# Block base broadcast kept in PSUM, and the end of the edge loop rescheduled: wait depth, flush points and output timing

A Trainium2 kernel in Tile, reviewed for correctness before it was run.

## The reference

~~~python
import numpy as np
import jax
import jax.numpy as jnp
def _softmax(x, axis=-1):
    return jax.nn.softmax(x, axis=axis)
def _gelu(x):
    return jax.nn.gelu(x, approximate=True)
def _silu(x):
    return jax.nn.silu(x)
def _sigmoid(x):
    return jax.nn.sigmoid(x)
def _layernorm(x, axis=-1, eps=1e-05):
    m = jnp.mean(x, axis=axis, keepdims=True)
    v = jnp.var(x, axis=axis, keepdims=True)
    return (x - m) / jnp.sqrt(v + eps)
def _scatter_add(tgt, idx, src, axis=0):
    return tgt.at[idx].add(src)
def _segment_sum(src, seg, n):
    return jax.ops.segment_sum(src, seg, n)
kernel_name = 'mk_gnn_resnorm_d1_gnn_r8_23a17b'
def setup_inputs(seed: int=0):
    np.random.seed(seed)
    _w = jnp.asarray
    def _rec_inputs():
        import jax
        import jax.numpy as jnp
        _gk = jax.random.key(seed)
        x = -0.000202 + 1 * jax.random.normal(jax.random.fold_in(_gk, 1), (12500, 160), jnp.float32)
        src = jax.random.randint(jax.random.fold_in(_gk, 2), (400000,), 0, 12500, jnp.int32)
        dst = jax.random.randint(jax.random.fold_in(_gk, 3), (400000,), 0, 12500, jnp.int32)
        _o = jnp.argsort(dst, stable=True)
        src = src[_o]
        dst = dst[_o]
        edge_attr_4 = 0.0012443 + 1.0001 * jax.random.normal(jax.random.fold_in(_gk, 12), (400000, 4), jnp.float32)
        edge_attr_64 = 0.000127647 + 1.00004 * jax.random.normal(jax.random.fold_in(_gk, 13), (400000, 64), jnp.float32)
        node_vec1 = jax.random.uniform(jax.random.fold_in(_gk, 14), (12500, 1), jnp.float32, 0.0, 1)
        return (x, src, dst, edge_attr_4, edge_attr_64, node_vec1)
    x, src, dst, edge_attr_4, edge_attr_64, node_vec1 = _rec_inputs()
    def _L0_gnn_setup():
        import jax, jax.numpy as jnp
        import numpy as np
        N, E = (5000, 80000)
        S_IN, V_IN = (64, 32)
        S_MID, V_MID = (96, 128)
        S_OUT, V_OUT = (96, 32)
        R = 64
        FC_HID = 64
        W_NUMEL = 64 + 64 + 32 + 32 + 32
        NUM_NEIGHBORS = 16.0
        def _inv(d):
            return 1.0 / jnp.sqrt(jnp.float32(d))
        def _forward(node_features, node_attr, edge_attr, edge_scalars, lin1_ws, lin1_wv, fc_w1, fc_w2, sc_ws, sc_wv, lin2_ws, lin2_wv, edge_src, edge_dst):
            n = node_features.shape[0]
            s = node_features[:, :S_IN]
            v = node_features[:, S_IN:].reshape(n, V_IN, 3)
            a = node_attr
            sc_s = s @ sc_ws * a * _inv(S_IN)
            sc_v = jnp.einsum('nci,cd->ndi', v, sc_wv) * a[:, :, None] * _inv(V_IN)
            h_s = s @ lin1_ws * a * _inv(S_IN)
            h_v = jnp.einsum('nci,cd->ndi', v, lin1_wv) * a[:, :, None] * _inv(V_IN)
            hid = jax.nn.silu(edge_scalars @ fc_w1 * _inv(R))
            w = hid @ fc_w2 * _inv(FC_HID)
            w1, w2, w3, w4, w5 = jnp.split(w, [64, 128, 160, 192], axis=-1)
            es = h_s[edge_src]
            ev = h_v[edge_src]
            e0 = edge_attr[:, :1]
            e1 = edge_attr[:, 1:4]
            m_s1 = w1 * es * e0
            m_s2 = w4 * jnp.einsum('eci,ei->ec', ev, e1) * _inv(3)
            m_v1 = (w2 * es)[:, :, None] * e1[:, None, :]
            m_v2 = w3[:, :, None] * ev * e0[:, :, None]
            m_v3 = w5[:, :, None] * jnp.cross(ev, e1[:, None, :]) * _inv(2)
            mid_s = jnp.concatenate([m_s1, m_s2], axis=-1)
            mid_v = jnp.concatenate([m_v1, m_v2, m_v3], axis=1)
            inv_nn = 1.0 / jnp.sqrt(jnp.float32(NUM_NEIGHBORS))
            agg_s = jax.ops.segment_sum(mid_s, edge_dst, num_segments=n) * inv_nn
            agg_v = jax.ops.segment_sum(mid_v, edge_dst, num_segments=n) * inv_nn
            o_s = agg_s @ lin2_ws * a * _inv(S_MID)
            o_v = jnp.einsum('nci,cd->ndi', agg_v, lin2_wv) * a[:, :, None] * _inv(V_MID)
            pre_s = sc_s + o_s
            pre_v = sc_v + o_v
            scalars = jax.nn.silu(pre_s[:, :64])
            gates = jax.nn.sigmoid(pre_s[:, 64:96])
            gated = gates[:, :, None] * pre_v
            return jnp.concatenate([scalars, gated.reshape(n, 3 * V_OUT)], axis=-1)
        key = jax.random.key(seed)
        ks = jax.random.split(key, 13)
        return {'node_features': jax.random.normal(ks[0], (N, S_IN + 3 * V_IN), jnp.float32), 'node_attr': jnp.ones((N, 1), jnp.float32), 'edge_src': jax.random.randint(ks[1], (E,), 0, N), 'edge_dst': jax.random.randint(ks[2], (E,), 0, N), 'edge_attr': jax.random.normal(ks[3], (E, 4), jnp.float32), 'edge_scalars': jax.random.normal(ks[4], (E, R), jnp.float32), 'lin1_ws': jax.random.normal(ks[5], (S_IN, S_IN), jnp.float32), 'lin1_wv': jax.random.normal(ks[6], (V_IN, V_IN), jnp.float32), 'fc_w1': jax.random.normal(ks[7], (R, FC_HID), jnp.float32), 'fc_w2': jax.random.normal(ks[8], (FC_HID, W_NUMEL), jnp.float32), 'sc_ws': jax.random.normal(ks[9], (S_IN, S_OUT), jnp.float32), 'sc_wv': jax.random.normal(ks[10], (V_IN, V_OUT), jnp.float32), 'lin2_ws': jax.random.normal(ks[11], (S_MID, S_OUT), jnp.float32), 'lin2_wv': jax.random.normal(ks[12], (V_MID, V_OUT), jnp.float32)}
    _L0_gnn_all = _L0_gnn_setup()
    _L0_gnn_in = {k: v for k, v in _L0_gnn_all.items() if k in ('lin1_ws', 'lin1_wv', 'fc_w1', 'fc_w2', 'sc_ws', 'sc_wv', 'lin2_ws', 'lin2_wv')}
    del _L0_gnn_all
    return {'x': x, 'src': src, 'dst': dst, 'edge_attr_4': edge_attr_4, 'edge_attr_64': edge_attr_64, 'node_vec1': node_vec1, 'L0_gnn_lin1_ws': _L0_gnn_in['lin1_ws'], 'L0_gnn_lin1_wv': _L0_gnn_in['lin1_wv'], 'L0_gnn_fc_w1': _L0_gnn_in['fc_w1'], 'L0_gnn_fc_w2': _L0_gnn_in['fc_w2'], 'L0_gnn_sc_ws': _L0_gnn_in['sc_ws'], 'L0_gnn_sc_wv': _L0_gnn_in['sc_wv'], 'L0_gnn_lin2_ws': _L0_gnn_in['lin2_ws'], 'L0_gnn_lin2_wv': _L0_gnn_in['lin2_wv']}
def reference(x, src, dst, edge_attr_4, edge_attr_64, node_vec1, L0_gnn_lin1_ws, L0_gnn_lin1_wv, L0_gnn_fc_w1, L0_gnn_fc_w2, L0_gnn_sc_ws, L0_gnn_sc_wv, L0_gnn_lin2_ws, L0_gnn_lin2_wv):
    import jax
    import jax.numpy as jnp
    def _L0_gnn_ref(node_features, node_attr, edge_src, edge_dst, edge_attr, edge_scalars, lin1_ws, lin1_wv, fc_w1, fc_w2, sc_ws, sc_wv, lin2_ws, lin2_wv):
        import jax, jax.numpy as jnp
        import numpy as np
        N, E = (5000, 80000)
        S_IN, V_IN = (64, 32)
        S_MID, V_MID = (96, 128)
        S_OUT, V_OUT = (96, 32)
        R = 64
        FC_HID = 64
        W_NUMEL = 64 + 64 + 32 + 32 + 32
        NUM_NEIGHBORS = 16.0
        def _inv(d):
            return 1.0 / jnp.sqrt(jnp.float32(d))
        def _forward(node_features, node_attr, edge_attr, edge_scalars, lin1_ws, lin1_wv, fc_w1, fc_w2, sc_ws, sc_wv, lin2_ws, lin2_wv, edge_src, edge_dst):
            n = node_features.shape[0]
            s = node_features[:, :S_IN]
            v = node_features[:, S_IN:].reshape(n, V_IN, 3)
            a = node_attr
            sc_s = s @ sc_ws * a * _inv(S_IN)
            sc_v = jnp.einsum('nci,cd->ndi', v, sc_wv) * a[:, :, None] * _inv(V_IN)
            h_s = s @ lin1_ws * a * _inv(S_IN)
            h_v = jnp.einsum('nci,cd->ndi', v, lin1_wv) * a[:, :, None] * _inv(V_IN)
            hid = jax.nn.silu(edge_scalars @ fc_w1 * _inv(R))
            w = hid @ fc_w2 * _inv(FC_HID)
            w1, w2, w3, w4, w5 = jnp.split(w, [64, 128, 160, 192], axis=-1)
            es = h_s[edge_src]
            ev = h_v[edge_src]
            e0 = edge_attr[:, :1]
            e1 = edge_attr[:, 1:4]
            m_s1 = w1 * es * e0
            m_s2 = w4 * jnp.einsum('eci,ei->ec', ev, e1) * _inv(3)
            m_v1 = (w2 * es)[:, :, None] * e1[:, None, :]
            m_v2 = w3[:, :, None] * ev * e0[:, :, None]
            m_v3 = w5[:, :, None] * jnp.cross(ev, e1[:, None, :]) * _inv(2)
            mid_s = jnp.concatenate([m_s1, m_s2], axis=-1)
            mid_v = jnp.concatenate([m_v1, m_v2, m_v3], axis=1)
            inv_nn = 1.0 / jnp.sqrt(jnp.float32(NUM_NEIGHBORS))
            agg_s = jax.ops.segment_sum(mid_s, edge_dst, num_segments=n) * inv_nn
            agg_v = jax.ops.segment_sum(mid_v, edge_dst, num_segments=n) * inv_nn
            o_s = agg_s @ lin2_ws * a * _inv(S_MID)
            o_v = jnp.einsum('nci,cd->ndi', agg_v, lin2_wv) * a[:, :, None] * _inv(V_MID)
            pre_s = sc_s + o_s
            pre_v = sc_v + o_v
            scalars = jax.nn.silu(pre_s[:, :64])
            gates = jax.nn.sigmoid(pre_s[:, 64:96])
            gated = gates[:, :, None] * pre_v
            return jnp.concatenate([scalars, gated.reshape(n, 3 * V_OUT)], axis=-1)
        return _forward(node_features, node_attr, edge_attr, edge_scalars, lin1_ws, lin1_wv, fc_w1, fc_w2, sc_ws, sc_wv, lin2_ws, lin2_wv, edge_src, edge_dst)
    x = _layernorm(x + _L0_gnn_ref(x, node_vec1, src, dst, edge_attr_4, edge_attr_64, L0_gnn_lin1_ws, L0_gnn_lin1_wv, L0_gnn_fc_w1, L0_gnn_fc_w2, L0_gnn_sc_ws, L0_gnn_sc_wv, L0_gnn_lin2_ws, L0_gnn_lin2_wv), axis=-1)
    return x
_drawn_inputs = setup_inputs
def setup_inputs(seed=0):
    import zlib
    import numpy as np
    out = dict(_drawn_inputs(seed))
    spreads = {}
    factors = {}
    for name, (base, spread) in spreads.items():
        noise = np.random.default_rng([zlib.crc32(name.encode()), seed]).standard_normal(out[name].shape)
        drawn = base * np.exp(spread * noise) if base else spread * noise
        out[name] = jnp.asarray(drawn.astype(out[name].dtype))
    for name, factor in factors.items():
        out[name] = (out[name] * factor).astype(out[name].dtype)
    return out
~~~

## The kernel before

This version passed the check below.

~~~python
import math
from contextlib import ExitStack
import concourse.bass as bass
import concourse.tile as tile
from concourse import mybir
from concourse.bass import ds
from concourse.masks import make_identity
from concourse._compat import with_exitstack
F32 = mybir.dt.float32
I32 = mybir.dt.int32
I16 = mybir.dt.int16
BF16 = mybir.dt.bfloat16
AF = mybir.ActivationFunctionType
OP = mybir.AluOpType
AX = mybir.AxisListType
ENG = mybir.EngineType
PSUM = bass.MemoryType.PSUM
P = 128
S = 64
V = 32
V3 = 3 * V
D = S + V3
TB = 5
BG = 25
EG = BG * TB * P
BT = 3
EB = BT * P
W = 16
Q = 4
KB = 4
SIDE = KB * BT
CT = 2 * SIDE
AHEAD = 3 * CT
NF = 4
MARGIN = 128
NO = 16
NWT = 224
NPR = 2 * S + 3 * V3
ROWS = 4 * W
CYC = [(i, (i + 1) % 3, (i + 2) % 3) for i in range(3)]
PIECE = {k: n for n, k in enumerate(
    ("w2a", "w2b", "D0", "D1", "D2", "C0", "C1", "C2", "w1a", "w1b", "B0", "B1", "B2"))}
@with_exitstack
def gnn_kernel(
    ctx: ExitStack,
    tc: tile.TileContext,
    x,
    xs_t,
    xv_t,
    attr,
    src,
    dst,
    dst_b,
    ea,
    es_t,
    lin1_ws,
    lin1_wv,
    fc_w1,
    fc_w2,
    sc_ws,
    sc_wv,
    lin2_ws,
    lin2_wv,
    out,
):
    nc = tc.nc
    N = x.shape[0]
    NT = attr.shape[1]
    NP = NT * P
    G = src.shape[0]
    GT = src.shape[2]
    TT = G * GT
    NB = -(-TT // BT)
    RATE = round(N / NB)
    assert NP >= N - 1 + W
    consts = ctx.enter_context(tc.tile_pool(name="consts", bufs=1))
    dram = ctx.enter_context(tc.tile_pool(name="dram", bufs=1, space=bass.MemoryType.DRAM))
    h_tab = dram.tile([N, D], F32, name="h_tab")
    bounds = dram.tile([1, NB], I32, name="bounds")
    of_tile = dram.tile([1, NB * BT], I32, name="of_tile")
    least = dram.tile([1, 1], I32, name="least")
    in_order = ctx.enter_context(ExitStack())
    in_order.enter_context(tc.manual_schedule(
        engines={ENG.PE, ENG.DVE, ENG.Activation, ENG.Pool, ENG.SP}))
    rel = consts.tile([P, TT], I16, name="rel")
    rows = consts.tile([1, NB], I32, name="rows")
    early = consts.tile([1, 1], F32, name="early")
    zero = consts.tile([P, 1], F32, name="zero")
    nc.vector.memset(zero, 0.0)
    ones = consts.tile([1, P], F32, name="ones")
    nc.vector.memset(ones, 1.0)
    again = consts.tile([1, 1], I32, name="again")
    redo = consts.tile([1, 1], I32, name="redo")
    loads = ctx.enter_context(tc.tile_pool(name="loads", bufs=2))
    ends = ctx.enter_context(ExitStack())
    ends_pool = ends.enter_context(tc.tile_pool(name="ends", bufs=1))
    def quads(halves):
        out = []
        for t in range(0, max(halves), 2):
            out.append([(half, u) for u in range(t, t + 2) for half in range(2) if u < halves[half]])
        return out
    chunks = [(c, (SIDE, SIDE)) for c in range(0, TT - CT + 1, CT)]
    left = len(chunks) * CT
    if left < TT:
        assert BT <= TT - left < 2 * BT
        chunks.append((left, (BT, TT - left - BT)))
    def tile_of(c, half, u):
        t0, halves = chunks[c]
        return t0 + half * halves[0] + u
    steps = []
    for c, (_, halves) in enumerate(chunks):
        for i, slots in enumerate(quads(halves)):
            steps.append((c, i, [(tile_of(c, half, u), half, u) for half, u in slots]))
    slot_of = {}
    for _, _, tiles in steps:
        for t, _, _ in tiles:
            slot_of[t] = len(slot_of)
    aheads = {}
    def ahead(t):
        a0 = t // AHEAD * AHEAD
        if a0 not in aheads:
            n = min(AHEAD, TT - a0)
            idx = loads.tile([P, AHEAD], I32, name="idx")
            eat = loads.tile([P, AHEAD, 4], F32, name="eat")
            k = 0
            while k < n:
                g, u = divmod(a0 + k, GT)
                m = min(n - k, GT - u)
                nc.sync.dma_start(idx[:, k:k + m], src[g][:, u:u + m])
                nc.sync.dma_start(eat[:, k:k + m].rearrange("p t k -> p (t k)"),
                                  ea[g].rearrange("p t k -> p (t k)")[:, 4 * u:4 * (u + m)])
                k += m
            aheads[a0] = a0, idx, eat
        return aheads[a0]
    def index(t):
        a0, idx, _ = ahead(t)
        return idx[:, t - a0:t - a0 + 1]
    def by_slots(out, of, n, f):
        m = n // CT
        for u in range(SIDE if m else 0):
            o, i = out[:, 2 * u:2 * u + 1], of[:, u:u + 1]
            f(bass.AP(tensor=o.tensor, offset=o.offset,
                      ap=[o.ap[0], [CT * o.ap[1][0], m], [o.ap[1][0], 2], *o.ap[2:]]),
              bass.AP(tensor=i.tensor, offset=i.offset,
                      ap=[i.ap[0], [CT * i.ap[1][0], m], [SIDE * i.ap[1][0], 2], *i.ap[2:]]),
              u // BT, m)
        return m * CT
    def blocks_of(j):
        c, k = divmod(j, KB)
        n = -(-chunks[c][1][0] // BT)
        return 2 * KB * c + k, 2 * KB * c + n + k
    def in_pairs(a):
        return a.rearrange("o (c k h) -> o h c k", k=KB, h=2)
    ess = {}
    def load_chunk(c, queue=nc.sync):
        if c in ess:
            return
        t0, halves = chunks[c]
        es = ess[c] = loads.tile([2 * S, SIDE * P], F32, name="es")
        for half, n in enumerate(halves):
            to = es[half * S:(half + 1) * S]
            e0 = (t0 + half * halves[0]) * P
            queue.dma_start(to[:, :n * P], es_t[:, e0:e0 + n * P])
    ident = consts.tile([P, P], F32, name="ident")
    make_identity(nc, ident)
    iota_i = consts.tile([P, W], I32, name="iota_i")
    nc.gpsimd.iota(iota_i, pattern=[[1, W]], base=0, channel_multiplier=0)
    eps = consts.tile([P, 1], F32, name="eps")
    nc.vector.memset(eps, 1e-5)
    w1 = consts.tile([2 * S, 2 * S], F32, name="w1")
    nc.vector.memset(w1, 0.0)
    w2 = consts.tile([2 * S, 2, NWT], F32, name="w2")
    nc.vector.memset(w2, 0.0)
    l2 = consts.tile([P, 11, V3], F32, name="l2")
    nc.vector.memset(l2, 0.0)
    share = ends_pool.tile([1, NB], I32, name="share")
    even = NB // (2 * KB) * 2 * KB
    nc.gpsimd.iota(share[:, :even], pattern=[[2 * KB * RATE, even // (2 * KB)], [RATE, KB], [KB * RATE, 2]],
                   base=0, channel_multiplier=0)
    nc.gpsimd.iota(share[:, even:], pattern=[[RATE, NB - even]], base=even * RATE, channel_multiplier=0)
    U = 4
    dt = ends_pool.tile([P, TT], I32, name="dt")
    lo = ends_pool.tile([P, NB], F32, name="lo")
    CH = 4 * U * P
    starts = list(range(0, N, CH))
    with tc.tile_pool(name="nodes", bufs=len(starts)) as nodes, tc.tile_pool(
        name="nodes_ps", bufs=6, space=PSUM
    ) as nps, tc.tile_pool(name="z_ps", bufs=2, space=PSUM) as zps:
        loaded = []
        def load(c0):
            cn = min(CH, N - c0)
            quarters = 4 if cn == CH else 1
            assert quarters == 4 or cn <= U * P
            xa = nodes.tile([P, CH], F32, name="xa")
            nc.sync.dma_start(xa[:S, :cn], xs_t[:, c0:c0 + cn])
            nc.sync.dma_start(xa[S:, :cn], xv_t[:2 * V, c0:c0 + cn])
            xz = nodes.tile([P, U * P], F32, name="xz")
            cq = cn // quarters
            z = xv_t[2 * V:, c0:c0 + cq]
            if quarters == 4:
                nc.sync.dma_start(xz[:, :cq], bass.AP(tensor=z.tensor, offset=z.offset,
                                                      ap=[[z.ap[0][0], V], [cq, 4], [1, cq]]))
            else:
                nc.sync.dma_start(xz[S:S + V, :cq], z)
            loaded.append((c0, cn, quarters, cq, xa, xz))
        load(starts[0])
        at = consts.tile([P, NT], F32, name="at")
        nc.scalar.dma_start(at, attr)
        l1 = consts.tile([P, P], F32, name="l1")
        nc.vector.memset(l1, 0.0)
        nc.scalar.dma_start(l1[:S, :S], lin1_ws)
        for i in range(2):
            r = slice(S + i * V, S + (i + 1) * V)
            nc.scalar.dma_start(l1[r, r], lin1_wv)
        scales = [(l1[:S], 1.0 / math.sqrt(S)), (l1[S:], 1.0 / math.sqrt(V))]
        def scale():
            for m, by in scales:
                nc.vector.tensor_scalar_mul(m, m, by)
            scales.clear()
        def block_diagonal(name, w, n, scale, queue=nc.scalar):
            k = w.shape[0]
            m = consts.tile([n * k, n * k], F32, name=name)
            nc.vector.memset(m, 0.0)
            for i in range(n):
                queue.dma_start(m[i * k:(i + 1) * k, i * k:(i + 1) * k], w)
            if scale != 1.0:
                scales.append((m, scale))
            return m
        l1z = consts.tile([P, P], F32, name="l1z")
        nc.vector.memset(l1z, 0.0)
        for q in range(4):
            nc.scalar.dma_start(l1z[q:q + 4 * V - 3:4, q * V:(q + 1) * V], lin1_wv)
        scales.append((l1z, 1.0 / math.sqrt(V)))
        for m, by in scales:
            nc.scalar.mul(m, m, by)
        scales.clear()
        nc.scalar.dma_start(dt[0:1], dst[0:1])
        for c0 in starts[1:]:
            load(c0)
        index(0)
        raw = ends_pool.tile([2 * S, NWT], F32, name="raw")
        for half in range(2):
            r = slice(half * S, (half + 1) * S)
            nc.sync.dma_start(w1[r, r], fc_w1)
            nc.sync.dma_start(raw[r], fc_w2)
        def bases():
            firsts = dt[0:1, 0:(even - 1) * BT + 1:BT].rearrange("o (c h k) -> o h c k", k=KB, h=2)
            for half in range(2):
                nc.vector.tensor_copy(in_pairs(rows[:, :even])[:, half], firsts[:, half])
            nc.vector.tensor_copy(rows[:, even:], dt[0:1, even * BT:(NB - 1) * BT + 1:BT])
            base_f = ends_pool.tile([1, NB], F32, name="base_f")
            nc.vector.tensor_copy(base_f, rows)
            for b0 in range(0, NB, U * P):
                b1 = min(NB, b0 + U * P)
                ps = nps.tile([P, U, P], F32, name="hp").rearrange("p u c -> p (u c)")
                nc.tensor.matmul(ps[:, :b1 - b0], ones, base_f[:, b0:b1], start=True, stop=True)
                nc.scalar.copy(lo[:, b0:b1], ps[:, :b1 - b0])
            nc.vector.tensor_sub(share, rows, share)
            nc.vector.tensor_reduce(early, share, AX.X, OP.min)
            nc.vector.tensor_scalar(early, early, -float(MARGIN), None, op0=OP.is_lt)
        for c0, cn, quarters, cq, xa, xz in loaded:
            if c0 == 3 * CH:
                bases()
            ht = nodes.tile([P, 4 * U, D], F32, name="ht", bufs=3)
            nt = -(-cn // P)
            first = c0 // P
            full = cn // P
            for t0 in range(0, nt, U):
                ps = nps.tile([P, U, P], F32, name="hp")
                for t in range(t0, min(t0 + U, nt)):
                    n = min(P, cn - t * P)
                    nc.tensor.matmul(ps[:n, t - t0], xa[:, t * P:t * P + n], l1,
                                     start=True, stop=True)
                k = min(U, full - t0)
                nc.vector.tensor_mul(
                    ht[:, t0:t0 + k, :P], ps[:, :k],
                    at[:, first + t0:first + t0 + k, None].to_broadcast([P, k, P]))
                if t0 + k < nt <= t0 + U:
                    n = cn - full * P
                    nc.vector.tensor_scalar(ht[:n, full, :P], ps[:n, full - t0],
                                            at[:n, first + full:first + full + 1], None, op0=OP.mult)
            pz = zps.tile([P, U, 4, V], F32, name="pz")
            r = slice(0, P) if quarters == 4 else slice(S, S + V)
            by = l1z if quarters == 4 else l1[r, r]
            for u in range(-(-cq // P)):
                n = min(P, cq - u * P)
                nc.tensor.matmul(pz[:n, u, :quarters].rearrange("p q c -> p (q c)"),
                                 xz[r, u * P:u * P + n], by, start=True, stop=True)
            if quarters == 4:
                nc.vector.tensor_mul(
                    ht[:, :, P:].rearrange("p (q u) c -> p u q c", q=4), pz,
                    at[:, first:first + 4 * U].rearrange("p (q u) -> p u q", q=4)[:, :, :, None]
                    .to_broadcast([P, U, 4, V]))
            else:
                nc.vector.tensor_mul(ht[:, :full, P:], pz[:, :full, 0],
                                     at[:, first:first + full, None].to_broadcast([P, full, V]))
            if cn > full * P:
                n = cn - full * P
                nc.vector.tensor_scalar(ht[:n, full, P:], pz[:n, full, 0],
                                        at[:n, first + full:first + full + 1], None, op0=OP.mult)
            nc.gpsimd.dma_start(
                h_tab[c0:c0 + full * P, :].rearrange("(q p) d -> p q d", p=P), ht[:, :full])
            if cn > full * P:
                nc.sync.dma_start(h_tab[c0 + full * P:c0 + cn, :], ht[:n, full])
    load_chunk(0, nc.gpsimd)
    nc.gpsimd.dma_start(dt, dst)
    half_at = consts.tile([P, NT], F32, name="half_at")
    nc.vector.tensor_scalar_mul(half_at, at, 0.5)
    iota = consts.tile([P, W], F32, name="iota")
    nc.vector.tensor_copy(iota, iota_i)
    for half in range(2):
        r = slice(half * S, (half + 1) * S)
        at_c = 0
        for a, b in ((64, 128), (0, 64), (192, 224), (160, 192), (128, 160)):
            nc.vector.tensor_scalar_mul(w2[r, half, at_c:at_c + b - a], raw[r, a:b], 1.0 / math.sqrt(64))
            at_c += b - a
    scs = consts.tile([S, V3], F32, name="scs")
    nc.sync.dma_start(scs, sc_ws)
    scv = block_diagonal("scv", sc_wv, 3, 1.0 / math.sqrt(V), nc.sync)
    al_s = 0.25 / math.sqrt(96)
    al_v = 0.25 / math.sqrt(128)
    maps = [("s", 0, ("w1a", "w1b"), lin2_ws, 0, 0, al_s)]
    maps += [("v", 0, (f"B{i}",), lin2_wv, S, i * V, al_v) for i in range(3)]
    for i, j, l in CYC:
        maps += [("s", 1 + i, (f"C{i}",), lin2_ws, S, 0, al_s / math.sqrt(3)),
                 ("v", 1 + i, ("w2a", "w2b"), lin2_wv, 0, i * V, al_v),
                 ("v", 1 + i, (f"D{j}",), lin2_wv, S + V, l * V, -al_v / math.sqrt(2)),
                 ("v", 1 + i, (f"D{l}",), lin2_wv, S + V, j * V, al_v / math.sqrt(2))]
    terms = {}
    for to, part, pieces, w, r0, c0, by in maps:
        for k, piece in enumerate(pieces):
            four, at_p = divmod(PIECE[piece], 4)
            if four == 3:
                at_p = 3 - (len(PIECE) - 1) % 4 + at_p
            m = terms.setdefault((to, part, four), len(terms))
            at_r = at_p * V
            r = l2[at_r:at_r + V, m, c0:c0 + w.shape[1]]
            nc.sync.dma_start(r, w[r0 + k * V:r0 + (k + 1) * V])
            scales.append((r, by))
    assert len(terms) == 11
    scales.append((scs, 1.0 / math.sqrt(S)))
    def relative(out, of, b0, m):
        l = lo[:, 2 * b0:2 * b0 + 1]
        nc.vector.tensor_tensor(
            out, of, bass.AP(tensor=l.tensor, offset=l.offset,
                             ap=[l.ap[0], [2 * KB * l.ap[1][0], m], [l.ap[1][0], 2]]), op=OP.subtract)
    for t in range(by_slots(rel, dt, TT, relative), TT):
        nc.vector.tensor_tensor(rel[:, slot_of[t]:slot_of[t] + 1], dt[:, t:t + 1],
                                lo[:, t // BT:t // BT + 1], op=OP.subtract)
    scale()
    ends.close()
    in_order.close()
    sums = ctx.enter_context(tc.tile_pool(name="sums", bufs=1))
    acc = sums.tile([V3, 2, NP], F32, name="acc")
    ZP = 16
    assert NP % ZP == 0
    def clear(k):
        c = slice(k * (NP // ZP), (k + 1) * (NP // ZP))
        nc.scalar.copy(acc[:, :, c], zero[:V3, :, None].to_broadcast([V3, 2, NP // ZP]))
    class Banks:
        def __init__(self, pool, name, cols, bufs):
            self.tiles = [pool.tile([P, cols], F32, name=f"{name}{k}") for k in range(bufs)]
            self.next = 0
        def tile(self, shape, dtype, name, tag=None):
            t = self.tiles[self.next]
            self.next = (self.next + 1) % len(self.tiles)
            flat = t[:shape[0], :math.prod(shape[1:])]
            names = "abc"[:len(shape) - 1]
            return flat.rearrange(f"p ({' '.join(names)}) -> p {' '.join(names)}",
                                  **dict(zip(names[1:], shape[2:])))
    def hidden(pool, psum, es, halves, t0, n):
        ph = psum.tile([2 * S, Q * P], F32, name="ph", tag="misc")
        hid = pool.tile([2 * S, Q * P], F32, name="hid")
        ends = [max(0, min(n, m - t0)) for m in halves]
        assert ends[0] >= ends[1]
        for k, c0, c1 in ((2 * S, 0, ends[1]), (S, ends[1], ends[0])):
            if c1 > c0:
                c = slice(c0 * P, c1 * P)
                nc.tensor.matmul(ph[:k, c], w1[:k, :k], es[:k, t0 * P + c0 * P:t0 * P + c1 * P],
                                 start=True, stop=True)
                nc.scalar.activation(hid[:k, c], ph[:k, c], AF.Silu, scale=1.0 / math.sqrt(64))
        return hid
    def gather(pool, idx):
        hg = pool.tile([P, Q, D], F32, name="hg")
        for t, i in enumerate(idx):
            nc.gpsimd.indirect_dma_start(
                out=hg[:, t, :], out_offset=None, in_=h_tab,
                in_offset=bass.IndirectOffsetOnAxis(ap=i, axis=0))
        return hg
    def weights(psum, hid, slots):
        pw = psum.tile([P, Q, 256], F32, name="pw")
        n = len(slots)
        for t in range(0, n, 2):
            half, c = slots[t]
            m = min(2, n - t)
            assert half == 0 and all(slots[t + k] == (k, c) for k in range(m))
            nc.tensor.matmul(pw[:, t:t + m, :NWT], hid[:m * S, c * P:(c + 1) * P], w2[:m * S, :m],
                             start=True, stop=True)
        return pw
    def products(pool, pw, hg, n, between=None):
        pr = pool.tile([P, Q, NPR], F32, name="pr", bufs=3)
        full = pr[:, :n, PIECE["w2a"] * V:]
        two = bass.AP(tensor=full.tensor, offset=full.offset,
                      ap=[full.ap[0], full.ap[1], [(PIECE["w1a"] - PIECE["w2a"]) * V, 2], [1, S]])
        nc.vector.tensor_mul(
            two,
            pw[:, :n, :2 * S].rearrange("p t (k c) -> p t k c", k=2),
            hg[:, :n, None, :S].to_broadcast([P, n, 2, S]))
        if between:
            between.pop(0)()
        for k, first in enumerate(("D0", "C0", "B0")):
            first = PIECE[first] * V
            nc.vector.tensor_mul(
                pr[:, :n, first:first + V3].rearrange("p t (i c) -> p t i c", i=3),
                pw[:, :n, None, 2 * S + k * V:2 * S + (k + 1) * V].to_broadcast([P, n, 3, V]),
                hg[:, :n, S:].rearrange("p t (i c) -> p t i c", i=3))
            if between:
                between.pop(0)()
        return pr
    def select(pool, r, e):
        oh = pool.tile([P, W], F32, name="oh")
        nc.vector.tensor_tensor(oh, r.to_broadcast([P, W]), iota, op=OP.is_equal)
        sel = pool.tile([P, 1, 4, W], F32, name="sel1")
        nc.vector.tensor_mul(sel, oh[:, None, None, :].to_broadcast([P, 1, 4, W]),
                             e[:, None, :, None].to_broadcast([P, 1, 4, W]))
        return sel
    sorted_eat = {}
    def by_slot(t):
        a0, _, eat = ahead(t)
        if a0 not in sorted_eat:
            n = min(AHEAD, TT - a0)
            eas = loads.tile([P, AHEAD, 4], F32, name="eas")
            m = n // CT
            for u in range(0, SIDE if m else 0, 2):
                o, i = eas[:, 2 * u:2 * u + 1], eat[:, u:u + 1]
                nc.scalar.copy(
                    bass.AP(tensor=o.tensor, offset=o.offset,
                            ap=[o.ap[0], [4 * CT, m], [8, 2], [4, 2], [1, 4]]),
                    bass.AP(tensor=i.tensor, offset=i.offset,
                            ap=[i.ap[0], [4 * CT, m], [4, 2], [4 * SIDE, 2], [1, 4]]))
            m *= CT
            for k in range(m, n):
                o = slot_of[a0 + k] - a0
                nc.scalar.copy(eas[:, o], eat[:, k])
            sorted_eat[a0] = eas
        return sorted_eat[a0]
    def one_hot(tiles, pw):
        n = len(tiles)
        t0 = slot_of[tiles[0][0]]
        oh = pw[:, :n, NWT:NWT + W]
        nc.vector.tensor_tensor(oh, rel[:, t0:t0 + n, None].to_broadcast([P, n, W]),
                                iota[:, None, :].to_broadcast([P, n, W]), op=OP.is_equal)
        return oh
    def select_quad(pool, tiles, oh):
        n = len(tiles)
        u = slot_of[tiles[0][0]] % AHEAD
        sel = pool.tile([P, Q, 4, W], F32, name="sel", bufs=3)
        nc.vector.tensor_mul(
            sel[:, :n], oh[:, :, None, :].to_broadcast([P, n, 4, W]),
            by_slot(tiles[0][0])[:, u:u + n, :, None].to_broadcast([P, n, 4, W]))
        return sel
    def add_tile(pa, half, sel, t, pr, start, stop):
        nc.tensor.matmul(pa[half * ROWS:(half + 1) * ROWS, :NPR],
                         sel[:, t].rearrange("p k w -> p (k w)"), pr, start=start, stop=stop)
    def turned(psum, sa, tt, b, n):
        pt = psum.tile([P, 512], F32, name="pt", tag="misc")
        k = n * ROWS
        for four in range(4):
            c = min(four * P, NPR - P)
            nc.tensor.transpose(pt[:, four * P:four * P + k], sa[:k, c:c + P], ident[:k, :k])
        by = pt.rearrange("c (f b k n) -> c f k b n", f=4, b=2, k=4)
        nc.scalar.copy(tt[:, :6, b:b + n].rearrange("c (f k) b n -> c f k b n", f=2),
                       by[:, :2, 1:, :n])
        nc.scalar.copy(tt[:, 6:, b:b + n], by[:, 2:, 0, :n])
    def second(pool, psum, tt, nb):
        po = psum.tile([V3, 2, NO, W], F32, name="po", tag="misc")
        for k, to in enumerate("sv"):
            of = [key for key in terms if key[0] == to]
            for n, (_, part, four) in enumerate(of):
                assert part and four < 2 or not part and four >= 2
                r = slice(P - V if four == 3 else 0, P)
                a = tt[r, four * 3 + part - 1 if part else 4 + four]
                nc.tensor.matmul(po[:, k, :nb], l2[r, terms[to, part, four]], a[:, :nb],
                                 start=(n == 0), stop=(n == len(of) - 1))
        os = pool.tile([V3, 2, NO, W], F32, name="os", bufs=1)
        nc.scalar.copy(os[:, :, :nb], po[:, :, :nb])
        return os
    def add(base, os, b):
        window = acc[:, :, ds(base, W)]
        nc.vector.tensor_add(window, window, os[:, :, b])
    def finish(fin, psum, t0, nt, p, most=NF):
        whole = nt if p == P else nt - 1
        xt = fin.tile([P, most, D], F32, name="xt", bufs=2)
        held = []
        if whole < nt:
            nc.vector.memset(xt[:, whole], 0.0)
        parts = [(slice(t0 * P, (t0 + whole) * P), slice(0, whole), P)] if whole else []
        if whole < nt:
            parts.append((slice((t0 + whole) * P, (t0 + whole) * P + p), slice(whole, nt), p))
        for nodes_of, k, n in parts:
            nc.sync.dma_start(xt[:n, k], x[nodes_of, :].rearrange("(t p) d -> p t d", p=n))
        def turn(k):
            if not held:
                held.extend(fin.tile([P, most, *shape], F32, name=name) for name, shape in (
                    ("g", [V3]), ("y", [D]), ("st", [6]), ("mv", [2]), ("rs", [])))
            g, y = held[:2]
            c = (t0 + k) * P
            pp = psum.tile([P, 512], F32, name="pp", tag="misc")
            for m in range(2):
                nc.tensor.transpose(pp[:, m * V3:(m + 1) * V3], acc[:, m, c:c + P], ident[:V3, :V3])
            half = half_at[:, t0 + k:t0 + k + 1]
            nc.scalar.activation(g[:, k], pp[:, :V3], AF.Tanh, scale=half)
            pg = pp[:, 2 * V3:2 * V3 + D]
            def gate():
                nc.vector.scalar_tensor_tensor(pg[:, :S], g[:, k, :S], 1.0, pp[:, :S],
                                               op0=OP.add, op1=OP.mult)
                nc.vector.scalar_tensor_tensor(
                    pg[:, S:].rearrange("p (c i) -> p i c", i=3),
                    g[:, k, None, S:].to_broadcast([P, 3, V]), 1.0,
                    pp[:, V3:2 * V3].rearrange("p (i c) -> p i c", i=3),
                    op0=OP.add, op1=OP.mult)
                nc.vector.scalar_tensor_tensor(y[:, k], pg, half, xt[:, k],
                                               op0=OP.mult, op1=OP.add)
            return gate
        def moments():
            _, y, st, mv, _ = held
            for k in range(nt):
                nc.vector.bn_stats(st[:, k], y[:, k])
            for k in range(nt):
                nc.vector.bn_aggr(mv[:, k], st[:, k])
        def root():
            mv, rs = held[3:]
            nc.scalar.activation(rs[:, :nt], mv[:, :nt, 1], AF.Sqrt, bias=eps)
        def norm():
            _, y, _, mv, rs = held
            nc.vector.reciprocal(rs[:, :nt], rs[:, :nt])
            for k in range(nt):
                nc.vector.tensor_scalar(y[:, k], y[:, k], mv[:, k, 0:1], rs[:, k:k + 1],
                                        op0=OP.subtract, op1=OP.mult)
            for nodes_of, k, n in parts:
                nc.sync.dma_start(out[nodes_of, :].rearrange("(t p) d -> p t d", p=n), y[:n, k])
        return [lambda k=k: turn(k) for k in range(nt)] + [
            moments, root, norm]
    tiles_of_nodes = -(-N // P)
    LAST = NF
    jobs = [(t, min(NF, tiles_of_nodes - LAST - t), P)
            for t in range(0, tiles_of_nodes - LAST, NF)]
    last_job = (tiles_of_nodes - LAST, LAST, N - (tiles_of_nodes - 1) * P)
    with tc.tile_pool(
        name="fin", bufs=1
    ) as fin, tc.tile_pool(
        name="late", bufs=2
    ) as late, tc.tile_pool(name="edge", bufs=2) as edge, tc.tile_pool(
        name="deep", bufs=4
    ) as deep, tc.tile_pool(name="banks", bufs=1, space=PSUM) as banks:
        pw_ps = Banks(banks, "pw", Q * 256, 2)
        pa_ps = Banks(banks, "pa", 512, 2)
        misc_ps = Banks(banks, "misc", 512, 2)
        hids = {}
        def farthest(pool):
            far = pool.tile([P, 2], F32, name="far", bufs=1)
            def of(k, op):
                nc.vector.tensor_reduce(far[:, k:k + 1], rel, AX.X, op)
            def both():
                nc.vector.tensor_scalar(far[:, 0:1], far[:, 0:1], -float(W - 1), None, op0=OP.add)
                nc.vector.tensor_scalar(far[:, 1:2], far[:, 1:2], -1.0, None, op0=OP.mult)
                nc.vector.tensor_tensor(far[:, 0:1], far[:, 0:1], far[:, 1:2], op=OP.max)
                pf = misc_ps.tile([1, P], F32, name="pf", tag="misc")
                nc.tensor.transpose(pf, far[:, 0:1], ident)
                out = pool.tile([1, 1], F32, name="out_of", bufs=1)
                nc.vector.tensor_reduce(out, pf, AX.X, OP.max)
                nc.vector.tensor_scalar(again, out, 0.0, float(G), op0=OP.is_gt, op1=OP.mult)
                nc.vector.tensor_scalar(out, out, 0.0, None, op0=OP.is_gt)
                nc.vector.tensor_tensor(redo, early, out, op=OP.max)
            return {20: lambda: of(0, OP.max), 22: lambda: of(1, OP.min), 24: both}
        def fetch(n):
            if n < len(steps):
                c, i, tiles = steps[n]
                if i == 0:
                    load_chunk(c)
                for t, _, _ in tiles:
                    ahead(t)
        def hide(n):
            if n >= len(steps):
                return
            c, i, _ = steps[n]
            if i % 2:
                return
            load_chunk(c)
            hids[c, i // 2] = hidden(edge, misc_ps, ess[c], chunks[c][1], 2 * i, 4)
        CHN = 500
        def self_connection(c0):
            cn = min(CHN, N - c0)
            xs = loads.tile([S, CHN], F32, name="xs2", bufs=1)
            nc.sync.dma_start(xs[:, :cn], xs_t[:, c0:c0 + cn])
            xv = loads.tile([V3, CHN], F32, name="xv2", bufs=1)
            nc.sync.dma_start(xv[:, :cn], xv_t[:, c0:c0 + cn])
            def part(k, w, t):
                p = misc_ps.tile([V3, CHN], F32, name="psc", tag="misc")
                nc.tensor.matmul(p[:, :cn], w, t[:, :cn], start=True, stop=True)
                return lambda: nc.vector.tensor_add(acc[:, k, c0:c0 + cn], acc[:, k, c0:c0 + cn],
                                                    p[:, :cn])
            return [lambda: part(0, scs, xs), lambda: part(1, scv, xv)]
        pas = {}
        tts = {}
        turns = []
        maps_due, turns_due, adds = [], [], []
        def due(queue, n):
            out = []
            while queue and queue[0][0] <= n:
                out.append(queue.pop(0)[1:])
            return out
        def close(j, n):
            sa = late.tile([P, NPR], F32, name="sa")
            nc.scalar.copy(sa, pas.pop(j)[:, :NPR])
            turns_due.append((n + 2, j, sa))
        def turn_blocks(n, j, sa):
            if not turns:
                tts[0] = late.tile([P, 8, NO, W], F32, name="tt", bufs=1)
            turned(misc_ps, sa, tts[0], len(turns), 2)
            turns.extend((2 * j, 2 * j + 1))
            if len(turns) == NO or NB - 2 * j - 2 in (28, 18, 8, 2, 0):
                done = list(turns)
                turns.clear()
                maps_due.append((n + 1, done))
        def output(n, blocks):
            while adds:
                for a in add_up(adds[0][0]):
                    add(*a)
            os = second(late, misc_ps, tts[0], len(blocks))
            at_base = {}
            run = sorted(blocks)
            while run:
                m = 1
                while m < len(run) and run[m] == run[0] + m:
                    m += 1
                _, values = nc.values_load_multi_w_load_instructions(
                    rows[0:1, run[0]:run[0] + m], engines=[ENG.DVE], min_val=0, max_val=N - 1,
                    skip_runtime_bounds_check_because="every entry of dst is the index of a node")
                at_base.update(zip(run[:m], values))
                run = run[m:]
            adds.extend((n + 2, b, os, k, at_base[b]) for k, b in enumerate(blocks))
        assert NB % 2 == 0
        ended = set()
        def sum_up(n, tiles, pr, sel):
            for slot, (t, half, u) in sorted(enumerate(tiles), key=lambda k: (k[1][2], k[1][1])):
                k, m = divmod(u, BT)
                j = t // CT * KB + k
                b = blocks_of(j)[half]
                assert b == t // BT
                if j not in pas and m == 0:
                    pas[j] = pa_ps.tile([P, 512], F32, name="pa")
                stop = m == BT - 1 or t == TT - 1
                add_tile(pas[j], half, sel, slot, pr[:, slot], start=(m == 0), stop=stop)
                if stop:
                    ended.add(b)
                    if set(blocks_of(j)) <= ended:
                        close(j, n)
        def add_up(n):
            if not adds or adds[0][0] > n:
                return []
            _, b, os, k, base = adds.pop(0)
            waiting.discard(blocks_of(b // 2)[b % 2])
            return [(base, os, k)]
        waiting = set(range(NB))
        to_do = list(jobs)
        turning, doing = [], []
        def begin():
            if to_do and not turning and not doing:
                t, nt, p = to_do[0]
                end = (t + nt - 1) * P + p
                if not waiting or min(waiting) * RATE >= end + MARGIN:
                    job = finish(fin, misc_ps, *to_do.pop(0))
                    turning.extend(job[:nt])
                    doing.extend(job[nt:])
        with tc.manual_schedule(engines={ENG.PE, ENG.DVE, ENG.Activation, ENG.Pool}):
            fetch(0)
            hide(0)
            waits = []
            pieces = list(range(0, N, CHN))
            products_due = []
            checks = farthest(late)
            for n, (c, i, tiles) in enumerate(steps):
                if 2 <= n < 2 + ZP // 2:
                    for k in range(2):
                        clear(2 * (n - 2) + k)
                if n in checks:
                    checks[n]()
                fetch(n + 4)
                hg = gather(deep, [index(t) for t, _, _ in tiles])
                pw = weights(pw_ps, hids[c, i // 2], [(half, u - i // 2 * 4) for _, half, u in tiles])
                rest = turning.pop(0)() if turning else None
                step_on = not rest and doing.pop(0) if doing and not turning and not rest else None
                ready = []
                def first(n=n):
                    if rest:
                        rest()
                    ready.extend(add_up(n))
                oh = one_hot(tiles, pw)
                pr = products(edge, pw, hg, len(tiles), [first, lambda n=n: ready.extend(add_up(n))])
                sel = select_quad(edge, tiles, oh)
                for a in ready:
                    add(*a)
                if step_on:
                    step_on()
                begin()
                waits.append((tiles, pr, sel))
                if len(waits) > 2:
                    sum_up(n, *waits.pop(0))
                hide(n + 2)
                for blocks, in due(maps_due, n):
                    output(n, blocks)
                for j, sa in due(turns_due, n):
                    turn_blocks(n, j, sa)
                if products_due:
                    products_due.pop(0)()()
                if n % 30 == 13 and pieces:
                    products_due.extend([lambda: (lambda: None)] * 3 + self_connection(pieces.pop(0)))
            assert not pieces and not products_due
            last_steps = finish(fin, misc_ps, *last_job, most=LAST)
            n = len(steps)
            while waits:
                sum_up(n, *waits.pop(0))
            while turns_due or maps_due:
                n += 1
                for blocks, in due(maps_due, n):
                    output(n, blocks)
                for j, sa in due(turns_due, n):
                    turn_blocks(n, j, sa)
            assert len(adds) <= NO
            n += 2
            while adds:
                for a in add_up(n) + add_up(n):
                    add(*a)
            while turning or doing or to_do:
                begin()
                for f in turning:
                    f()()
                for f in doing:
                    f()
                turning.clear()
                doing.clear()
            for f in last_steps[:LAST]:
                f()()
            for f in last_steps[LAST:]:
                f()
        n_redo = nc.values_load(redo[0:1, 0:1], min_val=0, max_val=1)
        with tc.For_i(0, n_redo, 1):
            n_again = nc.values_load(again[0:1, 0:1], min_val=0, max_val=G)
            for half in range(2):
                nc.sync.dma_start(
                    bounds[:, :even].rearrange("o (c h k) -> o h c k", k=KB, h=2)[:, half],
                    in_pairs(rows[:, :even])[:, half])
            nc.sync.dma_start(bounds[:, even:], rows[:, even:])
            for t in range(BT):
                nc.sync.dma_start(of_tile[0].rearrange("(b t) -> b t", t=BT)[:, t:t + 1],
                                  bounds[0, :, None])
            with tc.For_i(0, n_again, 1) as g, tc.For_i(0, GT, 1) as k:
                t = g * GT + k
                idx = loads.tile([P, 1], I32, name="idx1", bufs=1)
                nc.sync.dma_start(idx, src[ds(g, 1), :, ds(k, 1)].rearrange("o p t -> p (o t)"))
                eat = loads.tile([P, 4], F32, name="eat1", bufs=1)
                nc.sync.dma_start(eat, ea[ds(g, 1), :, ds(k, 1)].rearrange("o p t k -> p (o t k)"))
                base0 = loads.tile([P, 1], I32, name="base1", bufs=1)
                nc.sync.dma_start(base0, of_tile[0:1, ds(t, 1)].to_broadcast([P, 1]))
                to = loads.tile([P, 1], I32, name="to1", bufs=1)
                nc.sync.dma_start(to, dst[:, ds(t, 1)])
                line = loads.tile([1, P], I32, name="line1", bufs=1)
                with nc.allow_non_contiguous_dma(reason="one tile's destinations"):
                    nc.sync.dma_start(line, dst[:, ds(t, 1)].rearrange("p o -> o p"))
                ends = loads.tile([1, 2], I32, name="ends1", bufs=1)
                for k, op in enumerate((OP.min, OP.max)):
                    nc.vector.tensor_reduce(ends[:, k:k + 1], line, AX.X, op)
                nc.sync.dma_start(least, ends[:, 0:1])
                low = loads.tile([P, 1], I32, name="low1", bufs=1)
                nc.sync.dma_start(low, least.to_broadcast([P, 1]))
                es = loads.tile([2 * S, SIDE * P], F32, name="es")
                nc.sync.dma_start(es[:S, :P], es_t[:, ds(t * P, P)])
                hid = hidden(edge, misc_ps, es, (1, 0), 0, 1)
                hg = gather(deep, [idx])
                pr = products(edge, weights(pw_ps, hid, [(0, 0)]), hg, 1)
                r = edge.tile([P, 1], F32, name="r", bufs=1)
                had = edge.tile([P, 2], F32, name="had", bufs=1)
                nc.vector.tensor_tensor(r, to, base0, op=OP.subtract)
                nc.vector.tensor_scalar(had[:, 0:1], r, 0.0, None, op0=OP.is_ge)
                nc.vector.tensor_scalar(had[:, 1:2], r, float(W), float(2 * NP), op0=OP.is_lt,
                                        op1=OP.mult)
                nc.vector.tensor_mul(had[:, 0:1], had[:, 0:1], had[:, 1:2])
                nc.vector.tensor_tensor(r, to, low, op=OP.subtract)
                nc.vector.tensor_add(r, r, had[:, 0:1])
                first = nc.values_load(ends[0:1, 0:1], min_val=0, max_val=N - 1)
                last = nc.values_load(ends[0:1, 1:2], min_val=0, max_val=N - 1)
                with tc.For_i(first, last + 1, W) as base:
                    base = nc.s_assert_within(
                        base, 0, N - 1, skip_runtime_bounds_check_because="it is at most `last`")
                    pa = pa_ps.tile([P, 512], F32, name="pa")
                    sel = select(late, r, eat)
                    add_tile(pa, 0, sel, 0, pr[:, 0], start=True, stop=True)
                    sa = late.tile([P, NPR], F32, name="sa")
                    nc.scalar.copy(sa[:ROWS], pa[:ROWS, :NPR])
                    tt = late.tile([P, 8, NO, W], F32, name="tt", bufs=1)
                    turned(misc_ps, sa, tt, 0, 1)
                    add(base, second(late, misc_ps, tt, 1), 0)
                    nc.vector.tensor_scalar_add(r, r, -float(W))
            for pool, job, most in [(fin, job, NF) for job in jobs] + [(fin, last_job, LAST)]:
                job_steps = finish(pool, misc_ps, *job, most=most)
                for f in job_steps[:job[1]]:
                    f()()
                for f in job_steps[job[1]:]:
                    f()
_WEIGHTS = ["lin1_ws", "lin1_wv", "fc_w1", "fc_w2", "sc_ws", "sc_wv", "lin2_ws", "lin2_wv"]
def kernel(**inputs):
    import numpy as _np
    import concourse.bacc as _bacc
    import concourse.tile as _tile
    from concourse import mybir as _mybir
    from concourse.bass_utils import run_bass_kernel_spmd as _run
    def given(name):
        return _np.asarray(inputs[name])
    x, src, dst = given("x"), given("src"), given("dst")
    n, e = x.shape[0], src.shape[0]
    nt = -(-(n - 1 + W) // P)
    attr = _np.zeros(nt * P, x.dtype)
    attr[:n] = given("node_vec1")[:, 0]
    tiles = BG * TB
    laid = {
        "x": x,
        "xs_t": x[:, :S].T,
        "xv_t": x[:, S:].reshape(n, V, 3).transpose(2, 1, 0).reshape(V3, n),
        "attr": attr.reshape(nt, P).T,
        "src": src.reshape(-1, tiles, P).transpose(0, 2, 1),
        "dst": dst.reshape(-1, P).T,
        "dst_b": dst.reshape(-1, EG),
        "ea": given("edge_attr_4").reshape(-1, tiles, P, 4).transpose(0, 2, 1, 3),
        "es_t": given("edge_attr_64").T,
        **{k: given(f"L0_gnn_{k}") for k in _WEIGHTS},
    }
    nc = _bacc.Bacc("TRN2", target_bir_lowering=False, num_devices=1)
    arrays, args = {}, []
    for name, a in laid.items():
        a = _np.ascontiguousarray(a)
        arrays[f"in_{name}_dram"] = a
        args.append(nc.dram_tensor(f"in_{name}_dram", a.shape, _mybir.dt.from_np(a.dtype),
                                   kind="ExternalInput").ap())
    args.append(nc.dram_tensor("out_0_dram", x.shape, F32, kind="ExternalOutput").ap())
    with _tile.TileContext(nc) as tc:
        gnn_kernel(tc, *args)
    r = _run(nc, [arrays], core_ids=[0])
    return r.results[0]["out_0_dram"]
~~~

## The change

The first part broadcasts the block bases with three matmuls into a PSUM tile that the `rel` subtraction reads directly, so the ScalarE copies and a 4 KiB per-partition SBUF buffer go away. The second part shortens the tail of the edge loop. The summing lag drops from two steps to one for the last four steps, two small final flushes become one flush of eight blocks, and the second-stage maps are kept out of the next-to-last step so that TensorE can reach the remaining transposes sooner.

~~~diff
--- before.py
+++ after.py
@@ -179,9 +179,9 @@
                    base=0, channel_multiplier=0)
     nc.gpsimd.iota(share[:, even:], pattern=[[RATE, NB - even]], base=even * RATE, channel_multiplier=0)
     U = 4
     dt = ends_pool.tile([P, TT], I32, name="dt")
-    lo = ends_pool.tile([P, NB], F32, name="lo")
+    base_f = ends_pool.tile([1, NB], F32, name="base_f")
     CH = 4 * U * P
     starts = list(range(0, N, CH))
     with tc.tile_pool(name="nodes", bufs=len(starts)) as nodes, tc.tile_pool(
         name="nodes_ps", bufs=6, space=PSUM
@@ -247,15 +247,9 @@
             firsts = dt[0:1, 0:(even - 1) * BT + 1:BT].rearrange("o (c h k) -> o h c k", k=KB, h=2)
             for half in range(2):
                 nc.vector.tensor_copy(in_pairs(rows[:, :even])[:, half], firsts[:, half])
             nc.vector.tensor_copy(rows[:, even:], dt[0:1, even * BT:(NB - 1) * BT + 1:BT])
-            base_f = ends_pool.tile([1, NB], F32, name="base_f")
             nc.vector.tensor_copy(base_f, rows)
-            for b0 in range(0, NB, U * P):
-                b1 = min(NB, b0 + U * P)
-                ps = nps.tile([P, U, P], F32, name="hp").rearrange("p u c -> p (u c)")
-                nc.tensor.matmul(ps[:, :b1 - b0], ones, base_f[:, b0:b1], start=True, stop=True)
-                nc.scalar.copy(lo[:, b0:b1], ps[:, :b1 - b0])
             nc.vector.tensor_sub(share, rows, share)
             nc.vector.tensor_reduce(early, share, AX.X, OP.min)
             nc.vector.tensor_scalar(early, early, -float(MARGIN), None, op0=OP.is_lt)
         for c0, cn, quarters, cq, xa, xz in loaded:
@@ -301,8 +295,13 @@
             nc.gpsimd.dma_start(
                 h_tab[c0:c0 + full * P, :].rearrange("(q p) d -> p q d", p=P), ht[:, :full])
             if cn > full * P:
                 nc.sync.dma_start(h_tab[c0 + full * P:c0 + cn, :], ht[:n, full])
+    lo_ps = ends.enter_context(tc.tile_pool(name="lo_ps", bufs=1, space=PSUM))
+    lo = lo_ps.tile([P, -(-NB // 512) * 512], F32, name="lo")
+    for b0 in range(0, NB, 512):
+        b1 = min(NB, b0 + 512)
+        nc.tensor.matmul(lo[:, b0:b1], ones, base_f[:, b0:b1], start=True, stop=True)
     load_chunk(0, nc.gpsimd)
     nc.gpsimd.dma_start(dt, dst)
     half_at = consts.tile([P, NT], F32, name="half_at")
     nc.vector.tensor_scalar_mul(half_at, at, 0.5)
@@ -618,9 +617,9 @@
             if not turns:
                 tts[0] = late.tile([P, 8, NO, W], F32, name="tt", bufs=1)
             turned(misc_ps, sa, tts[0], len(turns), 2)
             turns.extend((2 * j, 2 * j + 1))
-            if len(turns) == NO or NB - 2 * j - 2 in (28, 18, 8, 2, 0):
+            if len(turns) == NO or NB - 2 * j - 2 in (28, 18, 8, 0):
                 done = list(turns)
                 turns.clear()
                 maps_due.append((n + 1, done))
         def output(n, blocks):
@@ -704,13 +703,14 @@
                 if step_on:
                     step_on()
                 begin()
                 waits.append((tiles, pr, sel))
-                if len(waits) > 2:
+                while len(waits) > (2 if n + 4 < len(steps) else 1):
                     sum_up(n, *waits.pop(0))
                 hide(n + 2)
-                for blocks, in due(maps_due, n):
-                    output(n, blocks)
+                if n + 2 != len(steps):
+                    for blocks, in due(maps_due, n):
+                        output(n, blocks)
                 for j, sa in due(turns_due, n):
                     turn_blocks(n, j, sa)
                 if products_due:
                     products_due.pop(0)()()
~~~

## The check

The check is the build for the chip, then a run in the instruction-level simulator with its race detector on. The run must end, and the outputs must be finite and agree with the reference within bounds. The ways it can end:

A. it passes
B. a data race: two accesses to the same memory (SBUF, PSUM or DRAM) that nothing orders, a PSUM bank conflict among them
C. a semaphore race: a wait that different increments can meet, or an increment or clear that is not ordered with a wait and can change what the wait sees
D. deadlock or hang: instructions wait on each other for ever, whether the build finds the cycle, the simulator stops, or the run times out
E. NaN or inf turns up in an output or on the way
F. wrong values: finite, but they differ from the reference by more than the check allows
G. a read of memory that was never written or still holds another tile's data, or an access out of bounds
H. the build refuses the kernel: no space, an operand or instruction that the hardware rules do not allow, or a check of the builder such as low-precision accumulation
I. the chip stops the program with an error

## The review, before the run

**Sizes.** N = 12500 and TT = 3125, so NB = 1042 and `even` = 1040. There are 130 full chunks of 6 steps and a tail chunk (3, 2) of 2 steps, so `len(steps)` = 782.

**`lo` in PSUM.**
- The tile is 1536 fp32 columns, which is 3 banks. `nodes_ps` (6 banks) and `z_ps` (2) have closed before `lo_ps` opens, and `ends.close()` frees it before `banks` takes all 8.
- The matmuls cover 0:512, 512:1024 and 1024:1042, so each stays inside one bank with `start=True`.
- `relative` reads at most column 6 + 8·129 + 1 = 1039. The tail reads 1040 and 1041. The unwritten columns 1042 to 1535 are never read.
- The subtraction has one PSUM input, which the Trainium skill's PSUM page allows. Reads across banks already occur with `pw`.
- `base_f` is written on VectorE in `bases()` at `c0 == 3 * CH`, before the matmuls that read it. All tile accesses are tracked. Safe.

**Wait depth.** The threshold becomes 1 from n = 778.
- Step 775 is summed at n = 777, steps 776 and 777 at 778, 778 at 779, 779 at 780, 780 at 781, and 781 after the loop.
- Closes: j = 516 at 777, 517 at 778, 518 at 779, 519 at 780, 520 at 782. Turns are due two later: 779, 780, 781, 782, 784.

**`sa`, two slots.** At n = 779 the copy into the `sa` of 518 comes before the turn of 516, so three are outstanding. The same happens at n = 780.
- ScalarE then waits for TensorE transposes that come later in the code. Those transposes depend only on earlier work, so there is no cycle.
- The passing version already did this: 520 closed before 518 was turned.

**`pa` banks.** The bank reused for 519 was read by the copy of 517 one step earlier. Safe.

**`tt`, one slot, reached only through `tts[0]`.** This is the place that deserves the least trust. `turn_blocks` takes a new tile when the list is empty: `if not turns: tts[0] = late.tile(..., name="tt", bufs=1)`. `output` reads whatever is current: `second(late, misc_ps, tts[0], len(blocks))`. This is correct only if the output of one flush is emitted before the first turn of the next batch. The old loop guaranteed that, because outputs due at n ran before turns due at n.

The tail, trip by trip:
- n = 779: 516 is turned. `NB - 2 * j - 2` is 1042 − 1032 − 2 = 8, still in the tuple. The ten blocks 1024 to 1033 (j = 512 to 516) are flushed, `turns` is cleared and `maps_due` gets 780.
- n = 780: 780 + 2 = 782 equals `len(steps)`, so `if n + 2 != len(steps):` skips the output. The turn of 517 is due and `turns` is empty. `tts[0]` becomes a new tile and only block positions 0 and 1 are written.
- n = 781: the delayed `output` calls `second(..., tts[0], 10)`. It reads `a[:, :10]` of the new tile, whose positions 2 to 9 have not been written. The turn of 518 fills 2 and 3 only after this output.

The old tile has no reader left, so its release needs only its writes and the new tile takes the same slot. Nothing stalls, and the dependencies follow the new tile. Positions 2 to 9 still hold the earlier tile's bytes, and the simulator refuses that read.

If the read were let through, blocks 1024 and 1025 would receive the sums of 1034 and 1035, which would give finite wrong values.

**Last flush.** Dropping 2 from the tuple gives 517 to 520, eight blocks, within NO = 16 and all in one tile. `assert len(adds) <= NO` holds. `os` is drained by `while adds` before reuse.

**Races.** The stale read is ordered after ScalarE's writes through the new tile's dependency, so a race report is unlikely. No manual semaphores are involved. SBUF use falls.

Chances: A 4%, B 2%, C 1%, D 4%, E 5%, F 7%, G 75%, H 2%, I 0%.

Forecast: G.

## The result

The version read memory that it had not written, or went out of bounds.

~~~text
RuntimeError: Attempt to read data for sbuf tensor tt_33192 (id: 3896) accessed memory that's potentially conflicting with
  - tt_32892 (line 618, id: 3857)
~~~

## The repair

A later version passed the same check. Against the failing version:

~~~diff
--- before.py
+++ after.py
@@ -710,8 +710,8 @@
                 if n + 2 != len(steps):
                     for blocks, in due(maps_due, n):
                         output(n, blocks)
-                for j, sa in due(turns_due, n):
-                    turn_blocks(n, j, sa)
+                    for j, sa in due(turns_due, n):
+                        turn_blocks(n, j, sa)
                 if products_due:
                     products_due.pop(0)()()
                 if n % 30 == 13 and pieces:
~~~

## Why

**The fault.** `turn_blocks` and `output` share one variable, `tts[0]`. At the start of a batch, `if not turns:` leads to `tts[0] = late.tile([P, 8, NO, W], F32, name="tt", bufs=1)`. `output` reads whichever tile is current: `second(late, misc_ps, tts[0], len(blocks))`. This is correct only while a flushed batch is output before the first turn of the next batch.

The changed loop puts `output` under `if n + 2 != len(steps):` and leaves the `turns_due` loop outside it. In the one trip that the test skips, turns overtake output.

**The count.** With TT = 3125 there are 130 chunks of 6 steps and a tail of 2, so `len(steps)` is 782 and the skipped trip is n = 780.

- Pair j = 516 ends in step 775. It is summed and closed at n = 777 and turned at n = 779. There `NB - 2 * j - 2` is 1042 − 1032 − 2 = 8, which is in the tuple. The batch j = 512 to 516, ten blocks, is flushed, `turns` is cleared and the output is due at 780.
- Pair j = 517 ends in step 776, is closed at n = 778, and its turn is due at 780.
- At n = 780 the output is skipped but the turn of 517 runs. `turns` is empty, so `tts[0]` becomes a new tile, and `turned` writes only positions 0 and 1.
- At n = 781 the delayed `output` runs with ten blocks. `second` reads `a[:, :nb]` with `nb` = 10 from the new tile. Positions 2 to 9 were last written through the old tile.

The tag has one slot, so the two tiles share bytes. The message fits this: a read through `tt_33192` met memory that conflicts with `tt_32892`, created at line 618. By the diff's line numbers, line 618 is the `tts[0] = late.tile(...)` line. The old tile has no reader left, so only its own writes hold back the reuse of its slot.

**The repair.** It indents the `turns_due` loop under the same `if`. At n = 780 neither output nor turn now runs. `due` takes everything with a trip number at most n, so at n = 781 `output` runs first, on the old tile. Only then are 517 and 518 turned, both into the new tile.

This restores the order that the first version had on every trip, so it is a cure and not a way to quiet the check. Both moved lines belong to it.

**What is not involved.** The repair leaves the PSUM `lo` tile, the shorter wait depth and the shorter tuple in place, and that version passes. The count also shows that the wait depth does not matter here. Steps 775 and 776 are summed at 777 and 778 under the old rule as well, and 8 was already in the old tuple. The guard alone would therefore be enough to make the fault (not run).

**What is not settled.** The message names neither the reading instruction nor the trip. That the two tiles are the batches starting at j = 512 and j = 517 follows from the count. The redo loop's `tt` is an unlikely reader, since it writes position 0 and reads only position 0.

## On a chip

It would do harm on a chip (not run). The delayed maps would take the sums of j = 517 in positions 0 and 1, where those of j = 512 belong, while positions 2 to 9 would still hold the right old bytes, so some output rows would be finite but wrong with no error. This rests on the code alone.

## The review in hindsight

The review forecast G and named the cause that the run and the repair bear out. The deciding step was to state the hidden condition on `tts[0]`, "correct only if the output of one flush is emitted before the first turn of the next batch", and then to test it trip by trip through the tail instead of arguing in general.

Counting `len(steps)` to 782, and placing the output of the batch j = 512 to 516 and the turn of j = 517 on the same due trip, 780, showed that the new `if` lands on that trip. It also saw that the old tile loses its only reader. That excludes a stall on the single slot and leaves a stale read, which separates G from D. No real flaw shows in that chain.

## What to carry to other kernels

When a change delays one of two queued actions in a loop, check every piece of state that both reach through a shared variable, since their order within a trip may have been the only thing that kept it right. A tile looked up through such a variable at the time of use can be a newer tile than the one meant. Tile then orders accesses to the newer tile and does not notice. Guards that fire on a single trip need that trip counted out with the real sizes.
